# A change to a kernel

A Trainium2 kernel in raw Bass. Each change is traced through the code before it is run; then its result is given, and at the end why.

## The inputs

From the reference program:

~~~python
kernel_name = 'mk_xattn_ffn_d2_seqx_r8_3b5448'
~~~

The reference program's inputs, by name, type and shape:

~~~text
x: float32 [4, 256, 512]
ctx_4096: float32 [4, 1601, 512]
L0_xattn_Wq_d: float32 [512, 64]
L0_xattn_W_qk: float32 [64, 512]
L0_xattn_Wkv_d: float32 [512, 32]
L0_xattn_Wv_u: float32 [32, 512]
L0_ffn_weight_q: int32 [512, 512]
L0_ffn_scale: float32 [512, 4]
L0_ffn_zero_point: float32 [512, 4]
L0_ffn_bias: float32 [512]
L1_xattn_Wq: float32 [1536, 512]
L1_xattn_Wk: float32 [384, 512]
L1_xattn_Wv: float32 [384, 512]
L1_xattn_Wo: float32 [512, 1536]
L1_ffn_W: float32 [512, 512]
L1_ffn_b: float32 [512]
L1_ffn_A: float32 [512, 32]
L1_ffn_Bmat: float32 [32, 512]
L1_ffn_LiMEs: float32 [8, 32]
~~~

## The kernel

This version passes the check below. Parts that the changes do not touch are left out, as marked.

~~~python
from contextlib import ExitStack
import concourse.bass as bass
from concourse import mybir
F32 = mybir.dt.float32
F32R = mybir.dt.float32r
I32 = mybir.dt.int32
ALU = mybir.AluOpType
ACT = mybir.ActivationFunctionType
AX = mybir.AxisListType.X
ds = bass.ds
P = 128
BANK = 512
B, T, D = 4, 256, 512
# ... lines 14 to 19 left out
H1, KV1, HD1 = 16, 4, 96
S1 = float(HD1) ** -0.5
G = 4
NG = H0 // G
GC = G * T
QT = GC // P
# ... lines 26 to 68 left out
def shift_rows(dve, rows, turned, negid):
    return dve.tensor_tensor(rows.rearrange("p (j m) -> p j m", j=QT),
                             turned.rearrange("p (o m) -> p o m", o=1).broadcast_to([QT, QT, P]),
                             negid[:, :].rearrange("p (j o) -> p j o", o=1).broadcast_to([QT, QT, P]), ALU.mult)
def build(nc, A, out):
# ... lines 74 to 82 left out
    with ExitStack() as ctx:
# ... lines 84 to 86 left out
        negid = sb("negid", [QT, QT])
# ... lines 88 to 109 left out
def context_products(nc, A, ident, negid, ps, ln, wkvh, wkvl, wqh, wql, w0T, w1T, bias0, wqd, wqk, wvu, xa, cq,
# ... lines 111 to 120 left out
    with ExitStack() as ctx:
# ... lines 122 to 159 left out
        def groups(n):
# ... lines 161 to 167 left out
            order = [("k", n, 0), ("c", n - 1), ("k", n, 1), ("k", n, 2)]
            for t, g in enumerate(tiles):
                order += [g] + [("w", w) for w in ws[t:t + 1]]
            if n == N - 3:
                order += [("x", 0), ("x", 1)]
            if n == N - 2:
                order += [("cq",)]
            return order
# ... lines 176 to 189 left out
        order = list(at)
# ... lines 191 to 198 left out
        def transfers(n, per):
            return 16 * sum(per + (TILES[m % NP] == 4) for m in range(n % 2, n + 1, 2))
        def w_loads(w):
            return 16 * sum(1 for u in range(w % NW, w + 1, NW) if not F_0 <= u < F_1)
# ... lines 203 to 285 left out
        def _(pool):
# ... lines 287 to 296 left out
            ready.link(pool.affine_select(out=negid[:, :], in_=negid[:, :], compare_op=ALU.not_equal, fill=-1.0,
                                          base=0, pattern=[[-1, QT]], channel_multiplier=1))
        @block.tensor
        def _(pe):
            def open_bank(g):
                n = at[g][0]
                if n >= 4:
                    pe.wait_ge(*read(order[n - 4]))
                return bank_of(g)
            def turn(n):
# ... lines 307 to 309 left out
                pe.wait_ge(ctx_in[s], 16 * sum(1 + (TILES[m % NP] == 4) for m in range(s, n + 1, 3)))
# ... lines 311 to 399 left out
        def _(act):
# ... lines 401 to 418 left out
            def piece_hi(n):
# ... lines 420 to 422 left out
                for half in range(2):
                    act.wait_ge(tp, DC * n + 2 * half + 2)
                    src = ps[:, 2 * half * BANK:(2 * half + 2) * BANK].rearrange("p (c m) -> p c m", c=2)
                    act.copy(xh[:, n % 2, 2 * half:2 * half + 2, 0:k], src[:, :, 0:k]).then_inc(xh_done, 1)
            def weight(w):
                src = bank_of(("w", w)).rearrange("p (c m) -> p c m", c=DC)
                if w < F_0:
# ... lines 430 to 432 left out
                    act.copy(dst, src).then_inc(w_hi, 1)
                elif w < F_1:
                    act.wait_ge(*turned(("w", w)))
                    act.copy(w0T[:, :, (w - F_0) * P:(w - F_0 + 1) * P], src).then_inc(done["act"], 1)
                elif w >= F_O:
# ... lines 438 to 440 left out
                    act.copy(wo_out[:, w % 2, 0, :], bank_of(("w", w))[0:HD1, :]).then_inc(w_hi, 1)
            def keys_copy(n, j):
                if j % 2 == 0:
# ... lines 444 to 447 left out
                    act.copy(kst[:, k % 4, 0:SIZES[n % NP]], bank_of(g)[:, 0:SIZES[n % NP]]).then_inc(done["act"], 1)
            def values_copy(n, t):
                if t % 2:
# ... lines 451 to 455 left out
                    act.copy(vst[0:m, n % 2, :, t, :], bank_of(g)[0:m, HD0:WV].rearrange("p (k e) -> p k e", e=HD1))
                    act.copy(cn[0:m, n % 2, t, :].rearrange("p (r e) -> p r e", r=3),
                             bank_of(g)[0:m, 0:HD0].rearrange("p (o e) -> p o e", o=1).broadcast_to([m, 3, HD0]))\
                        .then_inc(done["act"], 1)
            def c_copy(n):
# ... lines 461 to 463 left out
                act.copy(cs[:, n % 2, 0:SIZES[n % NP]], bank_of(("c", n))[0:C0, 0:SIZES[n % NP]]).then_inc(c_hi, 1)
            for n in range(N + 1):
                for g in groups(n):
                    if g[0] == "w":
                        weight(g[1])
                        if g[1] == 0:
                            piece_hi(0)
                            act.wait_ge(w_d, 16)
                            act.copy(wkvh[:, :, WK:WK + HD0], wd[:, :, :]).then_inc(wd_hi, 1)
# ... lines 473 to 478 left out
                    elif g[0] == "x":
                        act.wait_ge(*turned(g))
                        act.copy(xaT[:, 2 * g[1]:2 * g[1] + 2, :], bank_of(g).rearrange("p (c m) -> p c m", c=2))\
                            .then_inc(done["act"], 1)
                    elif g[0] == "cq":
                        act.wait_ge(*turned(g))
                        act.copy(cq[:, :], bank_of(g)[0:LQ, 0:T]).then_inc(done["act"], 1)
# ... lines 486 to 572 left out
def latent_attention_and_ffn(nc, A, ident, negid, ps, ln, wkvh, wkvl, wqh, wql, w0T, bias0, wqd, wqk, wvu, xa, cq,
                             cst_scr, cv_scr, q_scr, k_scr, v_scr, x_scr):
    S = B * NG
# ... lines 576 to 579 left out
    NI = QT * len(cuts)
# ... lines 581 to 587 left out
    with ExitStack() as ctx:
# ... lines 589 to 598 left out
        cst = sb("cst", [HD1 + QT, 2, NC + 1], F32R)
        cv = sb("cv", [P, 2, KT, 64])
        ast = sb("ast", [HD1 + QT, H0 * T], F32R)
        pr = sb("pr", [P, NPR, GC])
        osb = sb("osb", [P, BANK])
        pm = sb("pm", [P, QT, len(cuts)])
        mx = sb("mx", [P, QT])
# ... lines 606 to 614 left out
        s_mm, exp_done, av_mm, o_done = sem("scores"), sem("probs"), sem("values"), sem("o_copied")
# ... lines 616 to 623 left out
        def maxima(s, first, end):
            return [("max", s, i) for i in range(first, end)] if s < S else []
        def beside(s):
# ... lines 627 to 646 left out
            main, ahead = [], maxima(s + 2, 0, LEAD)
            for i in range(LEAD, NI):
                main += extra.get(i, []) + maxima(s + 1, i, i + 1)
            if s + 1 == S:
                return main, [], tail
            return main, [("row", s + 1)] + ahead[:LEAD // 2], tail + ahead[LEAD // 2:]
        def before():
            out = [("a", 0, 0), ("a", 0, 1)] + maxima(0, 0, 2)
            for hp in range(2, 8):
                out += [("a", 0, hp)] + maxima(0, 5 * hp - 8, 5 * hp - 3)
            return out + [("row", 0)] + maxima(1, 0, LEAD)
        def after():
            e = B - 1
            return [("raise", S - 1), ("xt", e, 0, 0), ("xt", e, 0, 1), ("ffn", e, 0), ("ffn", e, 1),
# ... lines 661 to 685 left out
        def items():
            yield from before()
            for s in range(S):
# ... lines 689 to 694 left out
        at, order, count = {}, [], {"act": 0, "dve": 0}
        for g in items():
            count[last_reader(g)] += g[0] != "row"
            at[g] = (len(order), count[last_reader(g)])
            order.append(g)
# ... lines 700 to 760 left out
        def _(pool):
            ready = Chain(pool, const, 0)
            ready.link(pool.memset(cst[0:HD1, :, NC:NC + 1].bitcast(F32), 0.0))
            ready.link(pool.memset(cst[HD1:HD1 + QT, :, :].bitcast(F32), 1.0))
# ... lines 765 to 767 left out
        def _(pe):
            def scores(s, kt):
# ... lines 770 to 774 left out
                for half in range(2):
                    if 2 * n + half >= SB:
                        pe.wait_ge(exp_done, 2 * n + half - SB + 1)
                    mm = pe.matmul(bank((2 * n + half) % SB)[0:keys[kt], :],
                                   cst[0:HD1 + QT, b % 2, kt * P:kt * P + keys[kt]],
                                   ast[:, g * GC + half * BANK:g * GC + (half + 1) * BANK], start=True, stop=True)
                    mm.then_inc(s_mm, 1)
            def values(s, kt):
                n, b = s * KT + kt, s // NG
                if kt == 0 and s:
                    pe.wait_ge(o_done, s)
# ... lines 786 to 819 left out
            def ring_item(g):
                n, out = at[g][0], bank_of(g)
                if n >= RB:
                    pe.wait_ge(*read(order[n - RB]))
# ... lines 824 to 835 left out
                elif g[0] == "row":
                    pe.wait_ge(mxr_done, g[1] + 1)
                    mm = pe.transpose(out[0:QT, 0:P], mx[:, :], ident[:, :])
                elif g[0] == "raise":
                    pe.wait_ge(o_done, g[1] + 1)
# ... lines 841 to 874 left out
            for s in range(S):
# ... lines 876 to 885 left out
        def _(act):
# ... lines 887 to 894 left out
            def copy_o(s):
# ... lines 896 to 898 left out
                act.copy(osb[:, :], bank(OB)).then_inc(o_done, 1)
            def ring_item(g):
# ... lines 901 to 904 left out
                if g[0] == "xat":
                    act.copy(xaT[:, 2 * g[2]:2 * g[2] + 2, :], src.rearrange("p (c m) -> p c m", c=2)).then_inc(done["act"], 1)
                elif g[0] == "cq":
                    act.copy(cq[:, :], src[0:LQ, 0:T]).then_inc(done["act"], 1)
                elif g[0] == "a":
                    act.copy(ast[0:HD1, g[2] * BANK:(g[2] + 1) * BANK], src[0:HD1, :]).then_inc(ahi, 1)
                elif g[0] == "xt":
                    dst = (xth if g[2] else xT)[:, 2 * g[3]:2 * g[3] + 2, :]
                    act.copy(dst, src.rearrange("p (c m) -> p c m", c=2)).then_inc(xth_done if g[2] else done["act"], 1)
                else:
# ... lines 915 to 917 left out
                    if u < NQ:
                        act.copy(qst[:, u % 2, 0, :].bitcast(F32R), src).then_inc(qhi, 1)
                    elif u < NQ + NKL:
                        n = T if u == NQ + NKL - 1 else 2 * T
                        act.copy(qst[:, u % 2, 0, 0:n], src[:, 0:n]).then_inc(done["act"], 1)
                    else:
                        act.copy(latent_values()[:, :, u - NQ - NKL, :],
# ... lines 925 to 927 left out
            for s in range(S):
# ... lines 929 to 939 left out
        def _(dve):
# ... lines 941 to 974 left out
            def ring_item(g):
# ... lines 976 to 990 left out
                elif g[0] == "row":
                    grp = g[1] % NG
                    dve.wait_ge(*turned(g))
                    shift_rows(dve, ast[HD1:HD1 + QT, grp * GC:(grp + 1) * GC], src[0:QT, 0:P], negid).then_inc(row_done, 1)
# ... lines 995 to 1011 left out
                    else:
                        dve.wait_ge(xth_done, 2 * g[1] + g[3] + 1)
                        dve.tensor_tensor(xtl[:, cols, :], src.rearrange("p (c m) -> p c m", c=2), xth[:, cols, :],
                                          ALU.subtract).then_inc(done["dve"], 1)
                elif g[0] == "ffn":
                    _, e, t = g
                    xs = x[:, e % 2, t, :]
                    dve.wait_ge(*turned(g))
                    dve.tensor_tensor(xs, src, xs, ALU.add).then_inc(done["dve"], 1)
                    dve.wait_ge(*read(g))
                    chain.link(dve.tensor_tensor(xs, xs, bias0[:, :], ALU.add))
                    if t == TT - 1:
                        normalise(e, 1)
                else:
                    _, e, u = g
                    dve.wait_ge(qhi, NQ * e + u + 1)
                    dve.tensor_tensor(qst[:, u % 2, 1, :].bitcast(F32R), src, qst[:, u % 2, 0, :], ALU.subtract)\
                        .then_inc(done["dve"], 1)
            for g in to_read:
                ring_item(g)
def grouped_attention(nc, A, ident, negid, ps, ln, q_scr, k_scr, v_scr, x_scr, y_scr, z_scr, wo_scr, w1T, h8all, dlall):
    S = B * KV1
    KT = KT1
    keys = [P] * (KT - 1) + [NK - (KT - 1) * P]
    cuts = widths(NK, 4)
    NI = QT * len(cuts)
    KC = [(k0, n) for k0, n, _ in cuts]
    VC = [(0, 4), (4, 4), (8, 4), (12, 3)]
    K_AT, V_AT = 2, 7
    with ExitStack() as ctx:
        def sb(name, shape, dt=F32):
            return ctx.enter_context(nc.sbuf_tensor(name, shape, dt))
        def sem(name):
            return ctx.enter_context(nc.semaphore(name))
        kf = sb("kf", [HD1, NK])
        kh = sb("kh", [HD1 + QT, 3, NK + 1], F32R)
        kl = sb("kl", [HD1, 3, NK + 1], F32R)
        vf = sb("vf", [P, KT, HD1])
        vh = sb("vh", [P, 2, KT, HD1 + 1], F32R)
        vl = sb("vl", [P, 2, KT, HD1 + 1], F32R)
        qh = sb("qh", [HD1 + QT, 3, GC], F32R)
        ql = sb("ql", [HD1, 3, GC], F32R)
        woT = sb("woT", [HD1, 2, G, D], F32R)
        ph = sb("ph", [P, 2, GC], F32R)
        pl = sb("pl", [P, 2, GC], F32R)
        pf = sb("pf", [P, 2, BANK])
        xT = sb("xT1", [P, DC, T])
        x = sb("x1", [P, 2, TT, D])
        xn = sb("xn1", [P, TT, D])
        o = sb("o1", [P, GC])
        oh = sb("o1h", [HD1, GC], F32R)
        ol = sb("o1l", [HD1, GC], F32R)
        rec = sb("rec1", [P, G * TT])
        pm = sb("pm1", [P, QT, len(cuts)])
        mx = sb("mx1", [P, QT])
        aw = sb("aw", [P, DC, R])
        liT = sb("liT", [R, NE])
        bias8 = sb("bias8", [P, NE])
        zb = sb("zb", [R, T])
        sums = sb("sums", [QT, P])
        w_small, const = sem("w_small1"), sem("const1")
        k_in, v_in, q_in, x_in = sem("k_in"), sem("v_in"), [sem(f"q_in{i}") for i in range(3)], sem("x1_in")
        wo_in, sum_in = sem("wo_in"), sem("sum_in")
        kh_done, kl_done, vh_done, vl_done = sem("k_hi"), sem("k_lo"), sem("v_hi"), sem("v_lo")
        ring_mm, ring_done, mxr_done = sem("ring_product"), sem("ring_read"), sem("max_ready1")
        row_mm, row_done = sem("max_turned1"), sem("max_row1")
        s_mm, phi, exp_done, plo = sem("scores1"), sem("probs_hi"), sem("probs1"), sem("probs_lo")
        av_mm, o_done, n_done = sem("values1"), sem("o_copied1"), sem("x_normal")
        oh_done, ol_done = sem("o_hi"), sem("o_lo")
        y_st, z_st, step = sem("y_stored"), sem("z_stored"), sem("dve_step1")
        block = ctx.enter_context(nc.Block())
        OB, M0, RB, SB = 3, 5, 3, 3
        def bank(i, n=BANK):
            return ps[:, i * BANK:i * BANK + n]
        def beside(s):
            maxima = [("max", s + 1, i) for i in range(NI)] if s + 1 < S else []
            if s < 0:
                return [("max", 0, i) for i in range(NI)]
            if s == 0:
                return maxima
# ... lines 1092 to 1098 stand in the diff
            return order + maxima + ([("dl", e, 0)] if e >= 0 else [])
        def last_batch():
            e = B - 1
            return [("turn", e, 0), ("turn", e, 1), ("h", e, 0), ("h", e, 1), ("z", e, 0), ("h8", e, 0), ("dl", e, 0)]
        ring = {}
        for s in range(-1, S + 1):
            for item in beside(s) + (last_batch() if s == S else []):
                ring[item] = len(ring)
        def read(kind, a, i):
            return ring_done, ring[kind, a, i] + 1
        def columns(s):
            return slice((s % 3) * (NK + 1), (s % 3) * (NK + 1) + NK)
        @block.sync
        def _(sp):
            def load_k(s):
                b, kv = divmod(s, KV1)
                if s:
                    sp.wait_ge(kl_done, 4 * s)
                sp.dma_start(kf[:, :], k_scr[b, kv * HD1:(kv + 1) * HD1, :]).then_inc(k_in, 16)
            def load_v(s):
                b, kv = divmod(s, KV1)
                if s:
                    sp.wait_ge(vl_done, 4 * s)
                else:
                    sp.wait_ge(const, 1)
                sp.dma_start(vf[:, 0:KT - 1, :], v_scr[b, kv, :, 0:KT - 1, :]).then_inc(v_in, 16)
                sp.dma_start(vf[0:keys[-1], KT - 1, :], v_scr[b, kv, 0:keys[-1], KT - 1, :]).then_inc(v_in, 16)
            def load_q(s):
                b, kv = divmod(s, KV1)
                if s >= 3:
                    sp.wait_ge(s_mm, (s - 2) * KT * 2)
                for part, q in ((0, qh), (1, ql)):
                    src = q_scr[b, part, kv * G * HD1:(kv + 1) * G * HD1, :].rearrange("(g d) t -> d g t", g=G)
                    sp.dma_start(q[0:HD1, s % 3, :].bitcast(F32).rearrange("d (g t) -> d g t", g=G), src)\
                        .then_inc(q_in[s % 3], 16)
            def load_wo(s):
                if s:
                    sp.wait_ge(ring_mm, ring["out", s - 1, TT * G - 1] + 1)
                sp.dma_start(woT[:, :, :, :].bitcast(F32), wo_scr[s % KV1].rearrange("r d h m -> d r h m")).then_inc(wo_in, 16)
            def load_x(b):
                if b >= 2:
                    sp.wait_ge(y_st, 16 * (b - 1))
                sp.dma_start(x[:, b % 2, :, :].rearrange("p a d -> p (a d)"), x_scr[b]).then_inc(x_in, 16)
            def store(e):
                sp.wait_ge(*read("z", e, 0))
                sp.dma_start(z_scr[e], zb[:, :]).then_inc(z_st, 16)
                sp.wait_ge(*read("h", e, 1))
                sp.dma_start(y_scr[e], x[:, e % 2, :, :].rearrange("p a d -> p (a d)")).then_inc(y_st, 16)
            load_k(0)
            load_q(0)
            load_v(0)
            load_k(1)
            load_q(1)
            load_wo(0)
            load_x(0)
            load_q(2)
            load_k(2)
            load_v(1)
            for s in range(S):
                if s + 3 < S:
                    load_k(s + 3)
                if 0 < s:
                    load_wo(s)
                if s + 2 < S:
                    load_v(s + 2)
                if s % KV1 == 1 and s > 1:
                    store((s - 1) // KV1 - 1)
                if s % KV1 == 2 and s // KV1 + 1 < B:
                    load_x(s // KV1 + 1)
                if s + 3 < S:
                    load_q(s + 3)
            store(B - 1)
            sp.wait_ge(y_st, B * 16)
            sp.wait_ge(z_st, B * 16)
        @block.gpsimd
        def _(pool):
            ready = Chain(pool, const, 0)
            ready.link(pool.memset(vf[:, KT - 1, :], 0.0))
            ready.link(pool.memset(vh[:, :, :, HD1:HD1 + 1].bitcast(F32), 1.0))
            ready.link(pool.memset(vl[:, :, :, HD1:HD1 + 1].bitcast(F32), 0.0))
            ready.link(pool.memset(kh[HD1:HD1 + QT, :, :].bitcast(F32), 1.0))
            ready.link(pool.memset(kh[0:HD1, :, NK:NK + 1].bitcast(F32), 0.0))
            for n in range(S * KT):
                m = keys[n % KT]
                for half in range(2):
                    cols = slice(half * BANK, (half + 1) * BANK)
                    pool.wait_ge(exp_done, 2 * n + half + 1)
                    pool.tensor_tensor(pl[0:m, n % 2, cols], pf[0:m, half, :], ph[0:m, n % 2, cols].bitcast(F32),
                                       ALU.subtract).then_inc(plo, 1)
        @block.tensor
        def _(pe):
            def ring_item(kind, a, i):
                n = ring[kind, a, i]
# ... lines 1192 to 1203 left out
                elif kind == "sum":
                    pe.wait_ge(sum_in, (a + 1) * 16)
                    mm = pe.matmul(at[:, 0:QT], sums[:, :], ident[0:QT, 0:QT], start=True, stop=True)
                elif kind == "out":
# ... lines 1208 to 1212 left out
                    pe.matmul(at, oh[:, cols], woT[:, 0, h, :], start=True, stop=False)
                    pe.matmul(at, oh[:, cols], woT[:, 1, h, :], start=False, stop=False)
# ... lines 1215 to 1237 left out
            def max_rows(s):
                pe.wait_ge(mxr_done, s + 1)
                pe.transpose(bank(M0)[0:QT, 0:P], mx[:, :], ident[:, :]).then_inc(row_mm, 1)
# ... lines 1241 to 1257 left out
            def values(s, kt, fill):
                n = s * KT + kt
                if kt == 0:
                    pe.wait_ge(vl_done, 4 * s + 4)
                    if s:
                        pe.wait_ge(o_done, 2 * s)
                m = keys[kt]
                for half in range(2):
                    out, cols = bank(OB + half)[0:HD1 + 1, :], slice(half * BANK, (half + 1) * BANK)
                    pe.wait_ge(phi, 2 * n + half + 1)
                    pe.matmul(out, vh[0:m, s % 2, kt, :], ph[0:m, n % 2, cols], start=(kt == 0), stop=False)
                    pe.matmul(out, vl[0:m, s % 2, kt, :], ph[0:m, n % 2, cols], start=False, stop=False)
                    pe.wait_ge(plo, 2 * n + half + 1)
                    mm = pe.matmul(out, vh[0:m, s % 2, kt, :], pl[0:m, n % 2, cols], start=False, stop=(kt == KT - 1))
                    if half == 0:
                        fill()
                mm.then_inc(av_mm, 1)
            pe.wait_ge(const, 5)
            for item in beside(-1):
                ring_item(*item)
            max_rows(0)
            pe.wait_ge(w_small, 48)
            for s in range(S):
                items = iter(beside(s))
                def fill():
                    item = next(items, None)
                    if item:
                        ring_item(*item)
                if s == 0:
                    scores(0, 0, lambda: None)
                for kt in range(KT):
                    if kt + 1 < KT:
                        scores(s, kt + 1, fill)
                        fill()
                    elif s + 1 < S:
                        scores(s + 1, 0, lambda: None)
                    if s + 1 < S and kt == KT - 2:
                        max_rows(s + 1)
                    late = kt > KT - 4
                    values(s, kt, (lambda: None) if late else fill)
                    if not late:
                        fill()
                assert next(items, None) is None
            for item in beside(S) + last_batch():
                ring_item(*item)
        @block.scalar
        def _(act):
            act.dma_start(aw[:, :, :], A["L1_ffn_A"].rearrange("(c p) r -> p c r", p=P)).then_inc(w_small, 16)
            with nc.allow_non_contiguous_dma(reason="256 values"):
                act.dma_start(liT[:, :], A["L1_ffn_LiMEs"].rearrange("e r -> r e")).then_inc(w_small, 16)
            act.dma_start(bias8[:, :], A["L1_ffn_b"][0:NE].rearrange("(a n) -> a n", a=1).to_broadcast([P, NE]))\
                .then_inc(w_small, 16)
            def keys_hi(s, i):
                k0, n = KC[i]
                if i == 0:
                    act.wait_ge(k_in, 16 * (s + 1))
                    if s >= 3:
                        act.wait_ge(s_mm, (s - 2) * KT * 2)
                act.copy(kh[0:HD1, s % 3, k0:k0 + n], kf[:, k0:k0 + n]).then_inc(kh_done, 1)
            def values_hi(s, i):
                t0, n = VC[i]
                if i == 0:
                    act.wait_ge(v_in, 32 * (s + 1))
                    act.wait_ge(const, 5)
                    if s >= 2:
                        act.wait_ge(av_mm, (s - 1) * KT)
                act.copy(vh[:, s % 2, t0:t0 + n, 0:HD1], vf[:, t0:t0 + n, :]).then_inc(vh_done, 1)
            for i in range(4):
                keys_hi(0, i)
            for i in range(4):
                values_hi(0, i)
            for i in range(4):
                keys_hi(1, i)
            def probs(s, kt):
                n = s * KT + kt
                if n >= 2:
                    act.wait_ge(av_mm, n - 1)
                for half in range(2):
                    src = bank((2 * n + half) % SB)[0:keys[kt], :]
                    cols = slice(half * BANK, (half + 1) * BANK)
                    act.wait_ge(s_mm, 2 * n + half + 1)
                    act.activation(ph[0:keys[kt], n % 2, cols], src, ACT.Exp, scale=S1).then_inc(phi, 1)
# ... lines 1340 to 1350 stand in the diff
                        values_hi(s + 1, kt - V_AT)
                if s + 1 < S:
                    probs(s + 1, 0)
                act.wait_ge(av_mm, (s + 1) * KT)
                if s:
# ... lines 1356 to 1364 stand in the diff
                k0, n = KC[i]
                dve.wait_ge(kh_done, 4 * s + i + 1)
                dve.tensor_tensor(kl[:, s % 3, k0:k0 + n], kf[:, k0:k0 + n], kh[0:HD1, s % 3, k0:k0 + n].bitcast(F32),
                                  ALU.subtract).then_inc(kl_done, 1)
            def values_lo(s, i):
                t0, n = VC[i]
                dve.wait_ge(vh_done, 4 * s + i + 1)
                dve.tensor_tensor(vl[:, s % 2, t0:t0 + n, 0:HD1], vf[:, t0:t0 + n, :],
                                  vh[:, s % 2, t0:t0 + n, 0:HD1].bitcast(F32), ALU.subtract).then_inc(vl_done, 1)
            def max_all(s):
                dve.wait_ge(*read("max", s, NI - 1))
                if s:
                    dve.wait_ge(row_mm, s)
                dve.reduce_max(mx[:, :], pm[:, :, :], AX).then_inc(mxr_done, 1)
            def rows_of(s):
                dve.wait_ge(row_mm, s + 1)
                if s < 3:
                    dve.wait_ge(const, 5)
                shift_rows(dve, qh[HD1:HD1 + QT, s % 3, :], bank(M0)[0:QT, 0:P], negid).then_inc(row_done, 1)
            def ring_item(kind, a, i):
                n = ring[kind, a, i]
                at = bank(M0 + n % RB)
                if kind == "sum":
                    dve.wait_ge(oh_done, a + 1)
                    dve.tensor_tensor(ol[:, :], o[0:HD1, :], oh[:, :].bitcast(F32), ALU.subtract).then_inc(ol_done, 1)
                if kind == "max" and i == 0 and a:
                    dve.wait_ge(mxr_done, a)
                if kind == "sum" and a:
                    dve.wait_ge(*read("out", a - 1, TT * G - 1))
                if kind == "out":
                    dve.wait_ge(*(read("out", a, i - TT) if i >= TT else read("sum", a, 0)))
                    if i == 0:
                        dve.wait_ge(x_in, 16 * (a // KV1 + 1))
                if kind == "z" and a:
                    dve.wait_ge(z_st, 16 * a)
                dve.wait_ge(ring_mm, n + 1)
                if kind == "max":
                    j, ch = i // len(cuts), i % len(cuts)
                    ins = dve.reduce_max(pm[:, j, ch:ch + 1], at[:, 0:cuts[ch][1]], AX)
                elif kind == "sum":
                    ins = dve.reciprocal(rec[:, :], at[:, 0:QT])
                elif kind == "out":
                    xs = x[:, (a // KV1) % 2, i % TT, :]
                    ins = dve.scalar_tensor_tensor(xs, at, rec[:, i:i + 1], xs, ALU.mult, ALU.add)
                elif kind == "turn":
                    ins = dve.tensor_copy(xT[:, 2 * i:2 * i + 2, :], at.rearrange("p (c m) -> p c m", c=2))
                elif kind == "h":
                    ins = dve.tensor_tensor(x[:, a % 2, i, :], at, x[:, a % 2, i, :], ALU.add)
                elif kind == "z":
                    ins = dve.tensor_copy(zb[:, :], at[0:R, 0:T])
                elif kind == "h8":
                    ins = dve.tensor_tensor(h8all[:, a, :], at[:, 0:NE], bias8[:, :], ALU.add)
                else:
                    ins = dve.tensor_copy(dlall[:, a, :], at[:, 0:NE])
                ins.then_inc(ring_done, 1)
            chain = Chain(dve, step, 0)
            def normalise(e, pause):
                dve.wait_ge(*read("out", KV1 * e + KV1 - 1, TT * G - 1))
                layernorm(dve, chain, xn, x[:, e % 2, :, :], ln["st"], ln["mv"], ln["v"], ln["t"], ln["u"],
                          ln["y"], pause).then_inc(n_done, 1)
            for i in range(4):
                keys_lo(0, i)
            first = iter(beside(-1))
            for i in range(4):
                for _ in range(4):
                    ring_item(*next(first))
                values_lo(0, i)
            for i in range(4):
                for _ in range(4):
                    ring_item(*next(first))
                keys_lo(1, i)
            max_all(0)
            rows_of(0)
            dve.wait_ge(w_small, 48)
            for s in range(S):
                items = iter(beside(s))
                def fill(n):
                    for _ in range(n):
                        item = next(items, None)
                        if item:
                            ring_item(*item)
                if s % KV1 == 1 and s > 1:
                    normalise((s - 1) // KV1 - 1, lambda: fill(2))
                for kt in range(KT):
# ... lines 1449 to 1451 left out
                    if s + 2 < S and K_AT <= kt < K_AT + 4:
                        keys_lo(s + 2, kt - K_AT)
                    if s + 1 < S and V_AT <= kt < V_AT + 4:
# ... lines 1455 to 1457 left out
                    if s + 1 < S and kt == KT - 3:
                        max_all(s + 1)
                        rows_of(s + 1)
            for item in beside(S):
                ring_item(*item)
            normalise(B - 1, lambda: None)
            for item in last_batch():
                ring_item(*item)
# ... lines 1466 to 1611 left out
~~~

## The check

Each version is built for the chip and then run in the instruction-level simulator with its race detector on. The run must end, and the outputs must be finite and agree with the reference within bounds. A version can fail by a data race, a semaphore race, a deadlock, NaN or inf, wrong values, a read of memory that it has not written, or a refusal by the build. The simulator fills memory that was never written with NaN and refuses most reads of bytes that still belong to an earlier tile.

## Change 1, to the kernel above

~~~diff
--- before.py
+++ after.py
@@ -1092,7 +1092,7 @@
             e = (s - 1) // KV1 - 1 if s % KV1 == 1 else -1
             later = [[], [], [], [("turn", e, 0), ("turn", e, 1)], [], [("h", e, 0)], [("h", e, 1)], [("z", e, 0), ("h8", e, 0)]] \
                 if e >= 0 else [[]] * (TT * G)
-            order, maxima = maxima[:8] + [("sum", s - 1, 0)], maxima[8:]
+            order, maxima = maxima[:12] + [("sum", s - 1, 0)], maxima[12:]
             for i in range(TT * G):
                 order += maxima[:2] + [("out", s - 1, i)] + later[i]
                 maxima = maxima[2:]
@@ -1340,11 +1340,17 @@
                     if 2 * n + half >= 2:
                         act.wait_ge(plo, 2 * n + half - 1)
                     act.activation(pf[0:keys[kt], half, :], src, ACT.Exp, scale=S1).then_inc(exp_done, 1)
+            def send_sums(s):
+                act.wait_ge(o_done, 2 * s + 2)
+                act.dma_start(sums[:, :], o[HD1:HD1 + 1, :].rearrange("o (j m) -> o j m", j=QT)).then_inc(sum_in, 16)
+                act.copy(oh[:, :], o[0:HD1, :]).then_inc(oh_done, 1)
             probs(0, 0)
             for s in range(S):
                 for kt in range(KT):
                     if kt:
                         probs(s, kt)
+                    if kt == 1 and s:
+                        send_sums(s - 1)
                     if s + 2 < S and K_AT <= kt < K_AT + 4:
                         keys_hi(s + 2, kt - K_AT)
                     if s + 1 < S and V_AT <= kt < V_AT + 4:
@@ -1356,9 +1362,7 @@
                     act.wait_ge(ring_mm, ring["out", s - 1, TT * G - 1] + 1)
                 for half in range(2):
                     act.copy(o[0:HD1 + 1, half * BANK:(half + 1) * BANK], bank(OB + half)[0:HD1 + 1, :]).then_inc(o_done, 1)
-                act.wait_ge(o_done, 2 * s + 2)
-                act.dma_start(sums[:, :], o[HD1:HD1 + 1, :].rearrange("o (j m) -> o j m", j=QT)).then_inc(sum_in, 16)
-                act.copy(oh[:, :], o[0:HD1, :]).then_inc(oh_done, 1)
+            send_sums(S - 1)
         @block.vector
         def _(dve):
             def keys_lo(s, i):
~~~

### Trace

1. The hunks, in order.
 - `beside`: twelve maxima, not eight, precede `("sum", s - 1, 0)`. This touches the ring order, `ring_mm`/`ring_done` indices and ring banks 5 to 7.
 - `probs` area: a new `send_sums(s)` waits on `o_done`, issues the DMA `o` → `sums` (`sum_in`) and copies `o` → `oh` (`oh_done`). It is called as `send_sums(s - 1)` at `kt == 1`, after `probs(s, 1)`.
 - Loop end: the same three lines leave the tail of trip s, and `send_sums(S - 1)` follows the loop.

2. Does the list still hold every item once? S = 16; `VC` reaches tile 15, so KT = 15. `before` of the latent block lists 2 + 6·5 = 32 maxima for s = 0 there, and here the old split of 8 plus 16 plus remainder also works for any length. With QT = 8 and four cuts, NI = 32. New order: 12, sum, eight times (2 maxima + out), then 4 left: 32 + 9 = 41, or 48 with the seven items of an ended batch. The old order gave 8, sum, 16 + 8, then 8 left: 41 also. The PE assertion that `items` is exhausted sees the same count. At s = 16 the maxima list is empty, the slices are empty, and sum 15 with its outs remain.

3. Do positions near `max_rows` shift? `max(s+1, 31)` is still the last item except for `dl`, at the same ring number. The DVE `max_all` wait at kt = 12 and the use of bank M0 therefore meet the same end-of-list numbers as before. PE and DVE both walk `beside(s)`, so they agree.

4. Can PE stop at the sum before ACT can send it? Take s = 1. At the end of trip 0, ACT runs `probs(1, 0)`, waits `av_mm` 15, and copies `o`, giving `o_done` 2. In trip 1, `probs(1, 1)` has n = 16 and needs `av_mm` ≥ 15, `s_mm` ≥ 33 and 34, and `plo` ≥ 31 and 32. Those scores are issued by PE at kt = 0. `plo` comes from Pool after `exp_done` of `probs(1, 0)`. PE reaches list index 12 only after twelve earlier items; kt = 0 offers the fills in `scores`, one after it, and two around `values`. The body of `scores` is left out, but a handful of fills cannot consume twelve. The sum thus falls around kt = 2 or 3, after scores(1, 1). ACT then sends `sums` with no dependence on the sum.

5. Does `values(1, 0)` on PE wait for something now later? It waits `o_done` 2, which the unmoved copies still raise at the end of ACT trip 0. No cycle there.

6. Could DVE close a cycle? DVE at the sum waits `oh_done` a + 1, raised at ACT kt = 1. ACT at that point needs PE's kt = 0 scores, whose ring items are early maxima that DVE handles before index 12. In trips with `normalise`, the pauses call `fill(2)`; even if these reached the sum, the same chain supplies it. The first `turn` moves from list index 21 to 25, giving `normalise` more room. DVE's fill counts at the top of the kt loop are left out; they are untouched.

7. Are `o`, `oh` and `sums` overwritten early? Before `o` is rewritten at the end of trip s, ACT waits `ring_mm` of `out(s-1, 7)`. That matmul follows the sum product, which waited `sum_in`, so the DMA has read `o`. It also reads `oh`. The `ol` wait in the "out" branch is left out, but `ol` feeds those products in unchanged lines. The next `send_sums(s)` comes after that wait, so `sums` and `oh` are free.

8. Is the read of `o` ordered after the copies? `act.wait_ge(o_done, 2 * s + 2)` stands first in `send_sums`; called with s − 1 it asks 2s, both halves. The Trainium skill's DMA page says the issuing sequencer does any semaphore wait before dispatch, so this wait covers the DMA. At trip 15's end, `send_sums(15)` asks 32, reached.

9. Sync queue: `load_wo(s)` waits for `out(s-1, 7)`, now index 36, or 40 with the four inserted items, still inside trip s. `load_v(s + 2)` behind it is needed only at ACT trip s + 1, kt = 7. ACT's own end-of-trip wait on that product is likewise met within PE's trip.

10. Operands and shapes are the removed lines' own. The riskiest move is the delayed `sums` transfer against PE's sum; twelve leading maxima and the `kt == 1` placement close it. No fault was found; the forecast is a pass, with left-out fill counts the residual doubt.

Verdict before the run: it passes the check (chance of passing: 90 in 100).

### Result

The version deadlocked.

~~~text
DeadlockException: Deadlock detected!
simulate(): machine quiescent with 30 timeline(s) still parked — deadlock:
  core 0 I-10848: parked on SemWait { wait: SyncWait { sync_type: semaphore, id: 176, ant_name: Some("ring_product"), wait_mode: sem_ge_imm, wait_value: Some(668), wait_reg: None }, receive_overhead_ns: 0 }
  core 0 I-11774: parked on SemWait { wait: SyncWait { sync_type: semaphore, id: 183, ant_name: Some("probs1"), wait_mode: sem_ge_imm, wait_value: Some(454), wait_reg: None }, receive_overhead_ns: 35 }
  core 0 I-17709: parked on SemWait { wait: SyncWait { sync_type: semaphore, id: 171, ant_name: Some("sum_in"), wait_mode: sem_ge_imm, wait_value: Some(240), wait_reg: None }, receive_overhead_ns: 29 }
[cut]
~~~

## Trying a fix

The printed part (the rest is cut) shows Pool waiting for `probs1` 454, which is n = 226, half 1: `probs(15, 1)`. PE waits for `sum_in` 240, the sum of a = 14. `ring_product` 668 is the product of `("out", 14, 7)`, which fits `load_wo(15)`. In trip 15 `maxima` is empty, so `maxima[:12]` puts nothing before the sum. PE meets it at the first fill, likely inside `scores(15, 1, fill)` before its second half. ACT calls `send_sums(14)` only after `probs(15, 1)`, which needs that half: a cycle. The placement `if kt == 1 and s:` set it off. The last trip must send before `probs(15, 1)`. Doing this on ACT leaves the PE and DVE lists in agreement and keeps the delay in trips 1 to 14.

~~~diff
--- before.py
+++ after.py
@@ -1348,7 +1348,9 @@
             for s in range(S):
                 for kt in range(KT):
+                    if kt == 1 and s + 1 == S:
+                        send_sums(s - 1)
                     if kt:
                         probs(s, kt)
-                    if kt == 1 and s:
+                    if kt == 1 and 0 < s < S - 1:
                         send_sums(s - 1)
                     if s + 2 < S and K_AT <= kt < K_AT + 4:
~~~

At s = 15 neither `keys_hi` nor `values_hi` runs at kt = 0, so `send_sums(14)` again follows trip 14's copies directly, as in the passing kernel, and needs nothing from `scores(15, 1)`. Each sum is still sent exactly once. Trips 1 to 14 keep twelve maxima before the sum, and the wait numbers show them passed. The remaining risk is a race or wrong value that the stop hid; the `ring_mm` wait before `o` is rewritten makes that unlikely. Chance of passing: 94 in 100.

The patched version passed the check.

The run confirms that sending sum 14 before `probs(15, 1)` removes the cycle; the patched version was not run on a chip. The lines of `scores` that call the fill are left out, but the printed waits place it: Pool waits for `probs1` 454, so it has passed 453 and half 0 of `scores(15, 1)` was issued, while half 1 stands behind PE's wait for `sum_in` 240. The patch cures the fault and gives up the later send in trip 15 alone. "The last trip must send before" is too strong: a later sum in the lists of both PE and DVE would also serve.

## Why change 1 failed

The rule comes from the code: it is a circular semaphore wait, so a chip would hang too (not run). An engine that waits in its own program order for a transfer must not hold back the work that the sender does before sending it. Before the change, ACT sent the sums at the tail of the previous trip, ahead of `probs(s, 1)` of the trip whose list holds the sum, so the lines were safe however few maxima stood before the sum.

The trace in hindsight. Step 4 went wrong. It asked the right question, then ran only s = 1 and let "PE reaches list index 12 only after twelve earlier items" stand for all trips. Step 2 noticed an empty list but placed it only at s = 16: "At s = 16 the maxima list is empty". The printed `if s + 1 < S else []` empties it one trip earlier as well, in a trip that still runs the kt loop with fills.

Step 1 had already written "twelve maxima, not eight, precede" without that limit: in trip 15 none do. Step 6 repeated the error with "whose ring items are early maxima", and step 10 leaned on "twelve leading maxima". A trace of the last trip would have put the sum at index 0 of its list. The `fill` passed into `scores`, beside the `fill()` in `values` under `half == 0`, then makes a call between halves the natural case to test.

The counts of 41 and 48 items and the index 36 or 40 stand for trips 1 to 14. The patched version leaves those trips as the change made them.

To carry over. When a producer is moved later and list padding keeps its consumer behind it, recompute the consumer's index in every trip that still runs the loop, especially the last, where the padding items may not exist.
